# Re-split of the context low-half work between Pool and Vector, hi-first ordering of the expert matmuls, and a reordered hand-over from attention to the expert phase

A Trainium2 kernel in raw Bass, reviewed for correctness before it was run.

## The reference

~~~python
import numpy as np
import jax
import jax.numpy as jnp
def _softmax(x, axis=-1):
    return jax.nn.softmax(x, axis=axis)
def _gelu(x):
    return jax.nn.gelu(x, approximate=True)
def _silu(x):
    return jax.nn.silu(x)
def _sigmoid(x):
    return jax.nn.sigmoid(x)
def _layernorm(x, axis=-1, eps=1e-05):
    m = jnp.mean(x, axis=axis, keepdims=True)
    v = jnp.var(x, axis=axis, keepdims=True)
    return (x - m) / jnp.sqrt(v + eps)
def _scatter_add(tgt, idx, src, axis=0):
    return tgt.at[idx].add(src)
def _segment_sum(src, seg, n):
    return jax.ops.segment_sum(src, seg, n)
kernel_name = 'mk_flamingo_gated_d1_seqx_r4_2f8323'
def setup_inputs(seed: int=0):
    np.random.seed(seed)
    _w = jnp.asarray
    def _rec_inputs():
        import jax
        import jax.numpy as jnp
        _rk = jax.random.key(seed)
        x = -7.109e-05 + 0.9999 * jax.random.normal(jax.random.fold_in(_rk, 1), (16, 128, 1024), jnp.float32)
        _lenS = 128 - jax.random.randint(jax.random.fold_in(_rk, 7), (16,), 0, max(1, 128 // 4) + 1, jnp.int32)
        _lenS2 = 128 - jax.random.randint(jax.random.fold_in(_rk, 8), (16,), 0, max(1, 128 // 4) + 1, jnp.int32)
        _ctx_4096P = jax.random.normal(jax.random.fold_in(_rk, 11), (16, 16, 1024), jnp.float32)
        _ctx_4096c = jax.random.dirichlet(jax.random.fold_in(_rk, 511), 0.3 * jnp.ones((16,), jnp.float32), (16, 128))
        _ctx_4096t = jnp.einsum('bsk,bkd->bsd', _ctx_4096c, _ctx_4096P)
        _ctx_4096t = _ctx_4096t * jax.lax.rsqrt(jnp.mean(jnp.square(_ctx_4096t)) + 1e-12) * 0.953939
        ctx_4096 = -2.6191e-05 + 0.999952 * (_ctx_4096t + 0.3 * jax.random.normal(jax.random.fold_in(_rk, 611), (16, 128, 1024), jnp.float32))
        _g = jax.random.normal(jax.random.fold_in(_rk, 9001), (2, 1), jnp.float32)
        _g = jnp.sign(_g) * jnp.maximum(jnp.abs(_g), 1.0) + (_g == 0) * 1.0
        g_xattn = _g[0]
        g_ffn = _g[1]
        return (x, ctx_4096, g_xattn, g_ffn)
    x, ctx_4096, g_xattn, g_ffn = _rec_inputs()
    def _L0_xattn_setup():
        import jax, jax.numpy as jnp
        import numpy as np
        TEXT_DIM = 1024
        FEATURE_DIM = 1024
        def _xavier_uniform(key, shape):
            fan_in, fan_out = (shape[1], shape[0])
            limit = float(np.sqrt(6.0 / (fan_in + fan_out)))
            return jax.random.uniform(key, shape, jnp.float32, -limit, limit)
        key = jax.random.key(seed)
        k1, k2, k3, k4 = jax.random.split(key, 4)
        text = jax.random.normal(k1, (8, 512, TEXT_DIM), jnp.float32)
        features = jax.random.normal(k2, (8, 144, FEATURE_DIM), jnp.float32)
        Wq = _xavier_uniform(k3, (FEATURE_DIM, TEXT_DIM))
        bq = jnp.zeros((FEATURE_DIM,), jnp.float32)
        Wk = _xavier_uniform(k4, (FEATURE_DIM, FEATURE_DIM))
        bk = jnp.zeros((FEATURE_DIM,), jnp.float32)
        return {'text': text, 'features': features, 'Wq': Wq, 'bq': bq, 'Wk': Wk, 'bk': bk}
    _L0_xattn_all = _L0_xattn_setup()
    _L0_xattn_in = {k: v for k, v in _L0_xattn_all.items() if k in ('Wq', 'bq', 'Wk', 'bk')}
    del _L0_xattn_all
    def _L0_ffn_setup():
        import jax, jax.numpy as jnp
        import numpy as np
        IN_F = 1024
        OUT_F = 1024
        RANK = 8
        NUM_EXPERTS = 64
        TOP_K = 16
        ROUTER_DIM = 16
        ALPHA = 32
        SCALING = ALPHA / TOP_K
        BOTTLENECK = NUM_EXPERTS * RANK
        key = jax.random.key(seed)
        ks = jax.random.split(key, 5)
        x = jax.random.normal(ks[0], (4, 1024, IN_F), dtype=jnp.float32)
        bound_a = float(np.sqrt(6.0 / IN_F))
        A_w = jax.random.uniform(ks[1], (BOTTLENECK, IN_F), jnp.float32, -bound_a, bound_a)
        B_w = jax.random.normal(ks[2], (OUT_F, BOTTLENECK), dtype=jnp.float32) * 0.02
        Wq_w = jax.random.normal(ks[3], (ROUTER_DIM, IN_F), dtype=jnp.float32) * 0.02
        keys = jax.random.normal(ks[4], (NUM_EXPERTS, ROUTER_DIM), dtype=jnp.float32) * 0.01
        return {'x': x, 'A_w': A_w, 'B_w': B_w, 'Wq_w': Wq_w, 'keys': keys}
    _L0_ffn_all = _L0_ffn_setup()
    _L0_ffn_in = {k: v for k, v in _L0_ffn_all.items() if k in ('A_w', 'B_w', 'Wq_w', 'keys')}
    del _L0_ffn_all
    return {'x': x, 'ctx_4096': ctx_4096, 'g_xattn': g_xattn, 'g_ffn': g_ffn, 'L0_xattn_Wq': _L0_xattn_in['Wq'], 'L0_xattn_bq': _L0_xattn_in['bq'], 'L0_xattn_Wk': _L0_xattn_in['Wk'], 'L0_xattn_bk': _L0_xattn_in['bk'], 'L0_ffn_A_w': _L0_ffn_in['A_w'], 'L0_ffn_B_w': _L0_ffn_in['B_w'], 'L0_ffn_Wq_w': _L0_ffn_in['Wq_w'], 'L0_ffn_keys': _L0_ffn_in['keys']}
def reference(x, ctx_4096, g_xattn, g_ffn, L0_xattn_Wq, L0_xattn_bq, L0_xattn_Wk, L0_xattn_bk, L0_ffn_A_w, L0_ffn_B_w, L0_ffn_Wq_w, L0_ffn_keys):
    import jax
    import jax.numpy as jnp
    def _L0_xattn_ref(text, features, Wq, bq, Wk, bk):
        import jax, jax.numpy as jnp
        import numpy as np
        TEXT_DIM = 1024
        FEATURE_DIM = 1024
        def _xavier_uniform(key, shape):
            fan_in, fan_out = (shape[1], shape[0])
            limit = float(np.sqrt(6.0 / (fan_in + fan_out)))
            return jax.random.uniform(key, shape, jnp.float32, -limit, limit)
        Q = jnp.einsum('btx,dx->btd', text, Wq) + bq
        K = jnp.einsum('bpx,dx->bpd', features, Wk) + bk
        scale = 1.0 / jnp.sqrt(jnp.asarray(K.shape[-1], K.dtype))
        scores = jnp.einsum('btd,bpd->btp', Q, K) * scale
        attn = jax.nn.softmax(scores, axis=-1)
        attended = jnp.einsum('btp,bpd->btd', attn, features)
        return attended
    def _L0_ffn_ref(x, A_w, B_w, Wq_w, keys):
        import jax, jax.numpy as jnp
        import numpy as np
        IN_F = 1024
        OUT_F = 1024
        RANK = 8
        NUM_EXPERTS = 64
        TOP_K = 16
        ROUTER_DIM = 16
        ALPHA = 32
        SCALING = ALPHA / TOP_K
        BOTTLENECK = NUM_EXPERTS * RANK
        q = jnp.einsum('bsd,rd->bsr', x, Wq_w)
        scores = jnp.einsum('bsr,er->bse', q, keys)
        top_vals, top_idx = jax.lax.top_k(scores, TOP_K)
        top_w = jax.nn.softmax(top_vals, axis=-1)
        gate = jnp.sum(jax.nn.one_hot(top_idx, NUM_EXPERTS, dtype=top_w.dtype) * top_w[..., None], axis=-2)
        z = jnp.einsum('bsd,nd->bsn', x, A_w)
        z = z.reshape(*z.shape[:-1], NUM_EXPERTS, RANK)
        z_gated = (z * gate[..., None]).reshape(*z.shape[:-2], BOTTLENECK)
        out = jnp.einsum('bsn,on->bso', z_gated, B_w) * SCALING
        return out
    x = x + jnp.tanh(g_xattn[0]) * _L0_xattn_ref(_layernorm(x, axis=-1), ctx_4096, L0_xattn_Wq, L0_xattn_bq, L0_xattn_Wk, L0_xattn_bk)
    x = x + jnp.tanh(g_ffn[0]) * _L0_ffn_ref(_layernorm(x, axis=-1), L0_ffn_A_w, L0_ffn_B_w, L0_ffn_Wq_w, L0_ffn_keys)
    return x
_drawn_inputs = setup_inputs
def setup_inputs(seed=0):
    import zlib
    import numpy as np
    out = dict(_drawn_inputs(seed))
    spreads = {'L0_xattn_bq': (0.0, 0.52), 'L0_xattn_bk': (0.0, 0.8)}
    factors = {}
    for name, (base, spread) in spreads.items():
        noise = np.random.default_rng([zlib.crc32(name.encode()), seed]).standard_normal(out[name].shape)
        drawn = base * np.exp(spread * noise) if base else spread * noise
        out[name] = jnp.asarray(drawn.astype(out[name].dtype))
    for name, factor in factors.items():
        out[name] = (out[name] * factor).astype(out[name].dtype)
    return out
~~~

## The kernel before

This version passed the check below.

Parts that the change does not touch are left out, as marked.

~~~python
import concourse.bass as bass
from concourse import mybir
from contextlib import ExitStack
class SelfSync:
    def __init__(self, eng, sem):
        self.eng, self.sem, self.n = eng, sem, 0
    def restart(self):
        self.eng.sem_clear(self.sem)
        self.n = 0
    def done(self, ins):
        self.n += 1
        ins.then_inc(self.sem, 1)
        self.eng.wait_ge(self.sem, self.n)
def gated_xattn_moe(nc, x, x_t, ctx, ctx_t, smalls, ident_d, wq_d, wk_d, a_t, b_t, router_w, keys_t, out):
    f32, f32r, i32 = mybir.dt.float32, mybir.dt.float32r, mybir.dt.int32
    ALU, ACT, AX = mybir.AluOpType, mybir.ActivationFunctionType, mybir.AxisListType
    P = 128
    T, D = x.shape
    KD = D // P
    GT = 512
    NG = T // GT
    JB = GT // P
    NT = T // P
    H2 = D // 2
    NB = b_t.shape[0]
    KB = NB // P
    NE = keys_t.shape[1]
    RANK = NB // NE
    RD = keys_t.shape[0]
    ZC = NB // 2 + NE // 2
    SCALE = float(D) ** -0.5
    SCALING = 32 / 16
    EPS = 1e-5
    LOW = -3e38
    MAGIC = float(0x5F3759DF)
    x1_d = nc.dram_tensor("x1_scratch", (T, D), f32, kind="Internal").ap()
    ctx_mgr = ExitStack()
    with ctx_mgr:
        def sem(name):
            return ctx_mgr.enter_context(nc.semaphore(name))
        def persistent(name, shape, dt):
            return ctx_mgr.enter_context(nc.sbuf_tensor(name, shape, dt))
        class Region:
            def __init__(self):
                self.stack = ExitStack()
            def tensor(self, name, shape, dt):
                return self.stack.enter_context(nc.sbuf_tensor(name, shape, dt))
# ... lines 48 to 117 left out
        ps = ctx_mgr.enter_context(nc.psum_tensor("ps", [P, 8, 512], f32))
# ... lines 119 to 129 left out
        CD, CP = 3, KD - 3
# ... lines 131 to 144 left out
        POOL_A = (2, 5, 7)
        DVE_A = tuple(k for k in range(KD) if k not in POOL_A)
# ... lines 147 to 155 left out
        def wait_wk_used(eng, n):
            half, k = divmod(n, KD)
            if k == KD - 1:
                eng.wait_ge(mt_done, 8 * (half + 1))
            else:
                eng.wait_ge(wk_used, n - half + 1)
        def f(ap):
            return ap.bitcast(f32)
        @block.sync
        def _(sp):
            def load_wk(n):
                if n >= 2:
                    sp.wait_ge(wk_lo, n - 1)
                    sp.wait_ge(v_acc, n - 1)
                half, k = divmod(n, KD)
                sp.dma_start(wk_raw[:, n % 2, :], wk_d[k * P:(k + 1) * P, half * H2:(half + 1) * H2])\
                    .then_inc(wk_in[n % 2], 16)
            for k in range(KD):
# ... lines 174 to 180 left out
                if k > 0:
                    load_wk(k)
                else:
                    sp.dma_start(ident[:], ident_d).then_inc(ident_in, 16)
            def load_ct(g, h):
# ... lines 186 to 193 left out
            def load_xt(g):
                sp.dma_start(xt[:], x_t[:, bass.ds(g * GT, GT)].rearrange("(k p) t -> p k t", p=P))\
                    .then_inc(xt_in, 16)
            def load_c(g, j):
                sp.dma_start(c_nat[:, j, :], ctx[bass.ds(g * GT + j * P, P), :]).then_inc(c_in[j], 16)
            def load_x(g, j):
                sp.dma_start(x_nat[:, j, :], x[bass.ds(g * GT + j * P, P), :]).then_inc(x_in[j], 16)
            for j in range(JB):
                load_c(0, j)
            load_xt(0)
            sp.wait_ge(v_acc, 2 * KD)
            sp.dma_start(rw[:], router_w).then_inc(rk_in, 16)
            sp.dma_start(kt[:], keys_t).then_inc(rk_in, 16)
            for h in range(2):
                if h == 0:
                    sp.wait_ge(ct_lo, CD)
                sp.wait_ge(ct_pool, (KD // 2 - CD, CP)[h])
                load_ct(1, h)
            for j in range(JB):
                load_x(0, j)
            def group(g, more_ct, between=None):
                if more_ct:
                    for h in range(2):
                        if h == 0:
                            sp.wait_ge(ct_lo, g * CD + 2 * CD)
                        sp.wait_ge(ct_pool, g * CP + (CP + (KD // 2 - CD, CP)[h]))
                        load_ct(g + 2, h)
                sp.wait_ge(sc_done, g * JB + JB)
                load_xt(g + 1)
                for j in range(JB):
                    if j >= 1:
                        sp.wait_ge(x1_st[j - 1], g * 16 + 16)
                        sp.wait_ge(x1_stats, g * JB + j)
                        load_x(g + 1, j - 1)
                    sp.wait_ge(cn_lo, g * JB + (j + 1))
                    load_c(g + 1, j)
                    if between and j == JB - 1:
                        between()
                    sp.wait_ge(x1_done, g * JB + (j + 1))
                    sp.dma_start(x1_d[bass.ds(g * GT + j * P, P), :], x_nat[:, j, :]).then_inc(x1_st[j], 16)
                sp.wait_ge(x1_st[JB - 1], g * 16 + 16)
                sp.wait_ge(x1_stats, g * JB + JB)
                load_x(g + 1, JB - 1)
            def load_x1(t, slot):
                sp.dma_start(x1[slot][:], x1_d[bass.ds(t * P, P), :]).then_inc(x1_in[slot], 16)
            def load_first_weights():
                sp.wait_ge(g_done, NG * KD)
                for h in range(2):
                    if h == 1:
                        load_x1(0, 0)
                    sp.dma_start(at_raw[:, 4 * h:4 * h + 4, :],
                                 a_t[h * H2:(h + 1) * H2, :].rearrange("(k p) n -> p k n", p=P))\
                        .then_inc(a_in[h], 16)
                load_x1(1, 1)
            with sp.Fori(0, NG - 2) as g:
                group(g, True)
            group(NG - 2, False, load_first_weights)
            sp.wait_ge(sc_done, NT)
            for h in range(2):
                sp.dma_start(bt_raw[:, h * (KB // 2):(h + 1) * (KB // 2), :], b_t[h * (NB // 2):(h + 1) * (NB // 2), :].rearrange("(k p) n -> p k n", p=P))\
                    .then_inc(b_in[h], 16)
            load_x1(2, 2)
            load_x1(3, 3)
            def store_out(t, u):
                sp.wait_ge(fin_set, t + 1)
                sp.dma_start(out[bass.ds(t * P, P), :], x1[u][:]).then_inc(out_st[u], 16)
            def next_tile(t, u, n):
                sp.wait_ge(out_st[u], n)
                load_x1(t + 4, u)
            for j in range(JB):
                sp.wait_ge(x1_done, (NG - 1) * JB + j + 1)
                sp.dma_start(x1_d[(NG - 1) * GT + j * P:(NG - 1) * GT + (j + 1) * P, :], x_nat[:, j, :])\
                    .then_inc(x1_st[j], 16)
                store_out(j, j)
                next_tile(j, j, 16)
            for j in range(JB):
                sp.wait_ge(x1_st[j], 16 * NG)
            with sp.Fori(0, 2) as i:
                for w in range(4):
                    store_out(i * 4 + (w + 4), w)
                    next_tile(i * 4 + (w + 4), w, i * 16 + 32)
            for t in range(NT - 4, NT - 1):
                store_out(t, t % 4)
            for h in range(2):
                sp.wait_ge(last_fin, h + 1)
                cols = slice(h * H2, (h + 1) * H2)
                sp.dma_start(out[(NT - 1) * P:NT * P, cols], x1[3][:, cols]).then_inc(out_st[3], 16)
            for u in range(4):
                sp.wait_ge(out_st[u], 16 * (NT // 4 + (u == 3)))
        @block.gpsimd
        def _(pool):
            pool.memset(ones[:], 1.0).then_inc(ones_set, 1)
            def split_ct(g, k):
                pool.wait_ge(ct_hi, g * KD + (k + 1))
                nc.gpsimd.tensor_tensor(ct[:, 1, k, :], ct_raw[:, k, :], f(ct[:, 0, k, :]), ALU.subtract)\
                    .then_inc(ct_pool, 1)
            for n in range(2 * KD):
                pool.wait_ge(wk_hi, n + 1)
                nc.gpsimd.tensor_tensor(wk[:, n % 2, 1, :], wk_raw[:, n % 2, :], f(wk[:, n % 2, 0, :]),
                                        ALU.subtract).then_inc(wk_lo, 1)
                if n - (KD + 2) >= CD:
                    split_ct(0, n - (KD + 2))
            for k in (KD - 2, KD - 1):
                split_ct(0, k)
            def split_c(g, j):
                pool.wait_ge(cn_hi, g * JB + (j + 1))
                nc.gpsimd.tensor_tensor(cn[:, 1, :], c_nat[:, j, :], f(cn[:, 0, :]), ALU.subtract)\
                    .then_inc(cn_lo, 1)
            with pool.Fori(0, NG - 1) as g:
                for k in range(CD, KD):
                    split_ct(g + 1, k)
                for j in range(JB):
                    split_c(g, j)
            for k in POOL_A:
                pool.wait_ge(ar_hi, k + 2)
                nc.gpsimd.tensor_tensor(art[:, 1, k, :, 0:NB // 2],
                                        at_raw[:, k, :].rearrange("p (c n) -> p c n", c=2),
                                        f(art[:, 0, k, :, 0:NB // 2]), ALU.subtract).then_inc(ar_pool, 1)
            split_c(NG - 1, 0)
            for k in range(KB):
                pool.wait_ge(b_hi, k + 1)
                nc.gpsimd.tensor_tensor(bt[:, 1, k, :], bt_raw[:, k, :], f(bt[:, 0, k, :]), ALU.subtract)\
                    .then_inc(b_lo, 1)
            for j in range(1, JB):
                split_c(NG - 1, j)
        @block.scalar
        def _(act):
# ... lines 321 to 341 left out
            for b in range(8):
                evac_mt(0, b)
                if b == 3:
                    split_wk(KD + 1)
            def split_ct(g, k):
                act.wait_ge(ct_in[k // 4], g * 16 + 16)
                nc.scalar.activation(ct[:, 0, k, :], ct_raw[:, k, :], ACT.Copy).then_inc(ct_hi, 1)
# ... lines 349 to 355 left out
            def evac_g(g, i):
                act.wait_ge(g_done, g * KD + (i + 1))
                nc.scalar.activation(gbuf[:, i, :], ps[:, i % 2, :], ACT.Identity, bias=uk[:, i:i + 1])\
                    .then_inc(g_set, 1)
            act.wait_ge(uv_done, 1)
            nc.scalar.activation(uk[:], ps[:, 2, 0:KD + 1], ACT.Copy).then_inc(uk_set, 1)
# ... lines 362 to 372 left out
            def split_c(g, j):
# ... lines 374 to 376 left out
                nc.scalar.activation(cn[:, 0, :], c_nat[:, j, :], ACT.Copy).then_inc(cn_hi, 1)
            def evac_c(g):
                act.wait_ge(sc_done, g * JB + JB)
                nc.scalar.activation(c_bc[:], ps[:, 4, :], ACT.Identity, bias=uk[:, KD:KD + 1]).then_inc(cb_set, 1)
            with act.Fori(0, NG - 1) as g:
                act.wait_ge(g_done, g * KD + KD)
                for k in range(KD):
                    split_ct(g + 1, k)
                evac_c(g)
                split_c(g, 0)
                exp(g, 0)
                for j in range(JB):
# ... lines 389 to 393 left out
                    if j + 1 < JB:
                        split_c(g, j + 1)
            def split_a(k):
                act.wait_ge(a_in[k // 4], 16)
                nc.scalar.activation(art[:, 0, k, :, 0:NB // 2], at_raw[:, k, :].rearrange("p (c n) -> p c n", c=2),
                                     ACT.Copy).then_inc(ar_hi, 1)
            def split_b(k):
                act.wait_ge(b_in[k // (KB // 2)], 16)
                nc.scalar.activation(bt[:, 0, k, :], bt_raw[:, k, :], ACT.Copy).then_inc(b_hi, 1)
            def normalize(t, u, n):
                act.wait_ge(x1_in[u], n)
                nc.scalar.activation(xn[:], x1[u][:], ACT.Identity, bias=ln2[:, 1, bass.ds(t, 1)],
                                     scale=ln2[:, 0, bass.ds(t, 1)]).then_inc(xn_set, 1)
            def split_xt(s):
                for h in range(2):
                    act.wait_ge(xt_done, s * 2 + (h + 1))
                    nc.scalar.activation(xnt[:, 0, 4 * h:4 * h + 4, :].rearrange("p k t -> p (k t)"),
                                         ps[:, 2 + h, :], ACT.Copy).then_inc(xt_hi, 1)
            def split_zt(s, to=zgt):
                act.wait_ge(zt_done, s + 1)
                nc.scalar.activation(to[:, 0, :, :].rearrange("p k t -> p (k t)"), ps[:, 4, :], ACT.Copy)\
                    .then_inc(zt_hi, 1)
            def exp_top(s):
                act.wait_ge(top_done, s + 1)
                nc.scalar.activation(sc[:, 3, :], sc[:, 0, :], ACT.Exp, bias=neg_top[:]).then_inc(e_done, 1)
            last_g = NG - 1
            act.wait_ge(r_done, 1)
            nc.scalar.activation(art[:, 0, :, :, NB // 2:ZC],
                                 ps[:, 1, :].rearrange("p (k c e) -> p k c e", k=KD, c=2), ACT.Copy)\
                .then_inc(ar_hi, 1)
            for k in range(KD // 2):
                split_a(k)
            act.wait_ge(ln2_set, 1)
            normalize(0, 0, 16)
            evac_c(last_g)
            for k in range(KD // 2, KD):
                if k == KD // 2 + 1:
                    split_xt(0)
                split_a(k)
            split_c(last_g, 0)
            normalize(1, 1, 16)
            exp(last_g, 0)
            for k in range(KB):
                split_b(k)
            split_xt(1)
            for s in range(1, JB + 1):
                j = s - 1
                split_at(last_g, j)
                if s == 1:
                    exp_top(0)
                split_zt(s - 1)
                if j + 1 < JB:
                    exp(last_g, j + 1)
                if s + 1 == JB:
                    act.wait_ge(ln2_set, 2)
                normalize(s + 1, (s + 1) % 4, 16 * ((s + 1) // 4 + 1))
                if j + 1 < JB:
                    split_c(last_g, j + 1)
                exp_top(s)
                split_xt(s + 1)
            def tile(s, u, n):
                split_zt(s - 1)
                normalize(s + 1, u, n)
                exp_top(s)
                split_xt(s + 1)
            with act.Fori(0, 2) as i:
                for w in range(4):
                    if w == 2:
                        act.wait_ge(ln2_set, i + 3)
                    tile(i * 4 + (w + 5), (w + 2) % 4, i * 16 + 16 * ((w + 6) // 4 + 1))
            for s in range(NT - 3, NT - 1):
                tile(s, (s + 1) % 4, 16 * ((s + 1) // 4 + 1))
            split_zt(NT - 2)
            exp_top(NT - 1)
            split_zt(NT - 1, zgt_last)
        @block.vector
        def _(dve):
# ... lines 471 to 490 left out
            def add_to_v(n):
# ... lines 492 to 497 left out
                if k == 0:
                    nc.vector.tensor_scalar(vh, raw, bq_c[:, 0:1], None, ALU.mult).then_inc(v_acc, 1)
                else:
                    nc.vector.scalar_tensor_tensor(vh, raw, bq_c[:, k:k + 1], vh, ALU.mult, ALU.add)\
                        .then_inc(v_acc, 1)
# ... lines 503 to 507 left out
            for k in range(KD):
                raw = wq_raw[:, k % 2, :]
                for h in range(2):
                    dve.wait_ge(wq_in[k % 2][h], 16 * (k // 2 + 1))
                    last = nc.vector.bn_stats(bn[:, 6 * h:6 * h + 6], raw[:, h * H2:(h + 1) * H2])
                own.done(last)
                own.done(nc.vector.bn_aggr(mv[:], bn[:]))
                nc.vector.tensor_scalar(neg_mean_w[:, k:k + 1], mv[:, 0:1], -1.0, None, ALU.mult)\
# ... lines 516 to 523 left out
                if k == 0:
                    nc.vector.tensor_scalar(acc_u[:], raw, bk_c[:, 0:1], None, ALU.mult).then_inc(u_acc, 1)
                else:
                    nc.vector.scalar_tensor_tensor(acc_u[:], raw, bk_c[:, k:k + 1], acc_u[:],
                                                   ALU.mult, ALU.add).then_inc(u_acc, 1)
# ... lines 529 to 534 left out
            for b in range(8):
                evac_mt(0, b)
                if b == 3:
                    add_to_v(KD + 1)
            def split_ct(g, k):
                dve.wait_ge(ct_hi, g * KD + (k + 1))
                tt(ct[:, 1, k, :], ct_raw[:, k, :], f(ct[:, 0, k, :]), ALU.subtract).then_inc(ct_lo, 1)
            for n in range(KD + 2, 2 * KD):
                add_to_v(n)
                if n - (KD + 2) < CD:
                    split_ct(0, n - (KD + 2))
            dve.wait_ge(v_acc, 2 * KD)
            nc.vector.tensor_copy(kb_junk[:, 0:1], kb_part[:]).then_inc(uv_ready, 1)
            for b in range(8):
                evac_mt(1, b)
            dve.wait_ge(uv_done, 1)
            own.done(nc.vector.tensor_copy(v_bc[:].rearrange("p (h n) -> p h n", h=2), ps[:, 5:7, :]))
            def c_column(g, j):
                dve.wait_ge(c_in[j], g * 16 + 16)
                if not (isinstance(g, int) and g == 0 and j == 0):
                    dve.wait_ge(c_done, g * JB + j)
                nc.vector.scalar_tensor_tensor(acc_u[:], c_nat[:, j, :], 1.0, v_bc[:], ALU.mult, ALU.mult,
                                               accum_out=c_cols[:, j:j + 1]).then_inc(c_done, 1)
            for j in range(JB):
                c_column(0, j)
            def norm1(g, j):
                dve.wait_ge(x_in[j], g * 16 + 16)
                own.done(row_stats(x_nat[:, j, :]))
# ... lines 563 to 575 left out
            def split_at(g, j):
# ... lines 577 to 579 left out
                own.done(tt(att_scale[:, 1:2], att_scale[:, 0:1], tanh_g[:, 0:1], ALU.mult))
            def add_attended(g, j, bank):
                dve.wait_ge(att_done, g * JB + (j + 1))
                xj = x_nat[:, j, :].rearrange("p (h n) -> p h n", h=2)
                nc.vector.scalar_tensor_tensor(xj, ps[:, bank:bank + 2, :], att_scale[:, 1:2], xj,
                                               ALU.mult, ALU.add).then_inc(x1_done, 1)
                dve.wait_ge(x1_done, g * JB + (j + 1))
                row_stats(x_nat[:, j, :], mv2[:, j, :]).then_inc(x1_stats, 1)
                dve.wait_ge(x1_stats, g * JB + (j + 1))
            def norm2(g, j, n):
                rstd_of(mv2[:, j:j + n, 1], n)
                own.done(nc.vector.tensor_copy(ln2[:, 0, bass.ds(g * JB + j, n)], rs[:, 0, 0:n]))
                last = nc.vector.scalar_tensor_tensor(ln2[:, 1, bass.ds(g * JB + j, n)], mv2[:, j:j + n, 0], -1.0,
                                                      rs[:, 0, 0:n], ALU.mult, ALU.mult)
                if j + n == JB:
                    last.then_inc(ln2_set, 1)
                    dve.wait_ge(ln2_set, g + 1)
                else:
                    own.done(last)
            dve.wait_ge(tanh_done, 1)
            for j in range(2):
                norm1(0, j)
            with dve.Fori(0, NG - 1) as g:
                own.restart()
                for k in range(CD):
                    split_ct(g + 1, k)
                softmax_head(g, 0)
                for j in range(JB):
                    if j == JB - 1:
                        norm2(g, 0, JB - 1)
                    if j >= 1:
                        c_column(g + 1, j - 1)
                    split_at(g, j)
                    if j + 1 < JB:
                        softmax_head(g, j + 1)
                    if j < 2:
                        norm1(g, j + 2)
                    else:
                        norm1(g + 1, j - 2)
                    if j == JB - 1:
                        c_column(g + 1, j)
                    add_attended(g, j, 5)
                norm2(g, JB - 1, 1)
            own.restart()
            def split_a(k):
                dve.wait_ge(ar_hi, k + 2)
                tt(art[:, 1, k, :, 0:NB // 2], at_raw[:, k, :].rearrange("p (c n) -> p c n", c=2),
                   f(art[:, 0, k, :, 0:NB // 2]), ALU.subtract).then_inc(ar_lo, 1)
            def split_xt(s):
                for h in range(2):
                    dve.wait_ge(xt_hi, s * 2 + (h + 1))
                    tt(xnt[:, 1, 4 * h:4 * h + 4, :].rearrange("p k t -> p (k t)"), ps[:, 2 + h, :],
                       f(xnt[:, 0, 4 * h:4 * h + 4, :]).rearrange("p k t -> p (k t)"), ALU.subtract)\
                        .then_inc(xt_lo, 1)
            def split_zt(s, to=zgt):
                dve.wait_ge(zt_hi, s + 1)
                tt(to[:, 1, :, :].rearrange("p k t -> p (k t)"), ps[:, 4, :],
                   f(to[:, 0, :, :]).rearrange("p k t -> p (k t)"), ALU.subtract).then_inc(zt_lo, 1)
            def gates(s, u, bank=0):
                dve.wait_ge(z_done, s + 1)
                own.done(nc.vector.tensor_copy(sc[:, 0, :].rearrange("p (c e) -> p c e", c=2),
                                               ps[:, bank:bank + 2, NB // 2:ZC]))
                own.done(nc.vector.max(top8[:, 0:8], sc[:, 0, :]))
                nc.vector.tensor_scalar(neg_top[:], top8[:, 0:1], -1.0, None, ALU.mult).then_inc(top_done, 1)
# ... lines 644 to 649 left out
                nc.vector.tensor_tensor(
                    zg[:].rearrange("p (c e r) -> p c e r", c=2, r=RANK),
                    ps[:, bank:bank + 2, 0:NB // 2].rearrange("p c (e r) -> p c e r", r=RANK),
                    gate[:].rearrange("p (c e) -> p c e", c=2).unsqueeze(3).to_broadcast([P, 2, NE // 2, RANK]),
                    ALU.mult).then_inc(zg_set, 1)
# ... lines 655 to 657 left out
            def finish(s, u):
                dve.wait_ge(o_done, s + 1)
                xu = x1[u][:].rearrange("p (h n) -> p h n", h=2)
                nc.vector.scalar_tensor_tensor(xu, ps[:, 5:7, :], gate_scale[:, u:u + 1], xu, ALU.mult, ALU.add)\
                    .then_inc(fin_set, 1)
            last_g = NG - 1
            dve.wait_ge(ar_hi, 1)
            tt(art[:, 1, :, :, NB // 2:ZC], ps[:, 1, :].rearrange("p (k c e) -> p k c e", k=KD, c=2),
               f(art[:, 0, :, :, NB // 2:ZC]), ALU.subtract).then_inc(ar_lo, 1)
            for k in DVE_A:
                if k == DVE_A[4]:
                    split_xt(0)
                split_a(k)
            softmax_head(last_g, 0)
            norm1(last_g, 2)
            split_xt(1)
            gates(0, 0, 5)
            norm1(last_g, 3)
            for s in range(1, JB + 1):
                j = s - 1
                split_at(last_g, j)
                split_zt(s - 1)
                if j + 1 < JB:
                    softmax_head(last_g, j + 1)
                add_attended(last_g, j, 2)
                gates(s, s % 4)
                split_xt(s + 1)
                finish(s - 1, (s - 1) % 4)
            norm2(last_g, 0, JB)
            def tile(s, u):
                split_zt(s - 1)
                gates(s, u)
                split_xt(s + 1)
                finish(s - 1, (u - 1) % 4)
            with dve.Fori(0, 2) as i:
                own.restart()
                for w in range(4):
                    tile(i * 4 + (w + 5), (w + 1) % 4)
            own.restart()
            for s in range(NT - 3, NT - 1):
                tile(s, s % 4)
            split_zt(NT - 2)
            gates(NT - 1, 3)
            split_zt(NT - 1, zgt_last)
            finish(NT - 2, 2)
            for h in range(2):
                dve.wait_ge(last_o, h + 1)
# ... lines 705 to 708 left out
        def _(pe):
            HILO = ((0, 0), (0, 1), (1, 0))
# ... lines 711 to 713 left out
            for p in range(2):
                for k in range(KD):
                    n = p * KD + k
                    pe.wait_ge(wk_lo, n + 1)
                    for b in range(8):
                        h, j = divmod(b, 4)
                        if p == 0 and j == 0:
                            pe.wait_ge(wq_lo, 2 * k + h + 1)
                        if p == 1 and k == 0:
                            pe.wait_ge(mt_lo, b + 1)
                        for q, (a, c) in enumerate(HILO):
                            last = nc.tensor.matmul(ps[:, b, :], wk[:, n % 2, a, j * P:(j + 1) * P],
                                                    wq[:, c, k, h * H2:(h + 1) * H2],
                                                    start=(k == 0 and q == 0), stop=(k == KD - 1 and q == 2))
                        if k == KD - 1:
                            last.then_inc(mt_done, 1)
                    if k < KD - 1:
                        last.then_inc(wk_used, 1)
            def g_chunk(g, i):
                if not isinstance(g, int) or g > 0:
                    pe.wait_ge(g_set, g * KD + (i - 1))
                elif i >= 2:
                    pe.wait_ge(g_set, i - 1)
                else:
                    pe.wait_ge(mt_lo, 8 + i + 1)
                for k in range(KD):
                    if i == 0:
                        if k < CD:
                            pe.wait_ge(ct_lo, g * CD + (k + 1))
                        else:
                            pe.wait_ge(ct_pool, g * CP + (k - CD + 1))
                        if isinstance(g, int) and g == 0 and k >= 4:
                            pe.wait_ge(mt_lo, 8 + (k - 4) + 1)
                    for q, (a, c) in enumerate(HILO):
                        last = nc.tensor.matmul(ps[:, i % 2, :], mt[:, a, k, i * P:(i + 1) * P], ct[:, c, k, :],
                                                start=(k == 0 and q == 0), stop=(k == KD - 1 and q == 2))
                last.then_inc(g_done, 1)
            g_chunk(0, 0)
            pe.wait_ge(uv_ready, 1)
            pe.wait_ge(ones_set, 1)
            pe.wait_ge(mt_lo, 16)
            for i in range(KD):
                nc.tensor.matmul(ps[:, 2, i:i + 1], acc_u[:, i * P:(i + 1) * P], ones[:, 0:1], start=True, stop=True)
            nc.tensor.matmul(ps[:, 2, KD:KD + 1], ones[:], kb_part[:], start=True, stop=True)
            for h in range(2):
                last = nc.tensor.matmul(ps[:, 5 + h, :], ones[:], v_bc[:, h * H2:(h + 1) * H2], start=True, stop=True)
            last.then_inc(uv_done, 1)
            for i in range(1, KD):
                g_chunk(0, i)
            pe.wait_ge(ident_in, 16)
            def scores(g):
                pe.wait_ge(xt_in, g * 16 + 16)
                pe.wait_ge(g_set, g * KD + KD)
                for j in range(JB):
                    cols = slice(j * P, (j + 1) * P)
                    for k in range(KD):
                        nc.tensor.matmul(ps[:, 7, cols], xt[:, k, cols], gbuf[:, k, cols],
                                         start=(k == 0), stop=(k == KD - 1))
                    pe.wait_ge(c_done, g * JB + (j + 1))
                    nc.tensor.matmul(ps[:, 4, cols], c_cols[:, j:j + 1].to_broadcast([P, P]), ident[:],
                                     start=True, stop=True).then_inc(sc_done, 1)
            def transpose_probs(g, j):
                pe.wait_ge(exp_done, g * JB + (j + 1))
                nc.tensor.transpose(ps[:, 7, j * P:(j + 1) * P], probs[:, j % 2, :], ident[:]).then_inc(at_done, 1)
            def attend(g, j, bank):
                pe.wait_ge(at_lo, g * JB + (j + 1))
                pe.wait_ge(cn_lo, g * JB + (j + 1))
                for h in range(2):
                    for q, (a, c) in enumerate(HILO):
                        last = nc.tensor.matmul(ps[:, bank + h, :], at[:, a, :], cn[:, c, h * H2:(h + 1) * H2],
                                                start=(q == 0), stop=(q == 2))
                last.then_inc(att_done, 1)
            with pe.Fori(0, NG - 1) as g:
                scores(g)
                g_chunk(g + 1, 0)
                for j in range(JB):
# ... lines 790 to 793 left out
                    attend(g, j, 5)
                    if j + 1 < JB:
                        g_chunk(g + 1, 2 * j + 2)
            pe.wait_ge(rk_in, 32)
            pe.wait_ge(g_set, NG * KD)
            for k in range(KD):
                last = nc.tensor.matmul(ps[:, 1, k * NE:(k + 1) * NE], rw[:, k * P:(k + 1) * P], kt[:],
                                        start=True, stop=True)
            last.then_inc(r_done, 1)
            scores(NG - 1)
            def transpose_x(s):
                pe.wait_ge(xn_set, s + 1)
                for h in range(2):
                    for k in range(4):
                        c = 4 * h + k
                        last = nc.tensor.transpose(ps[:, 2 + h, k * P:(k + 1) * P], xn[:, c * P:(c + 1) * P], ident[:])
                    last.then_inc(xt_done, 1)
            def experts_in(s, ks=range(KD), first=False, bank=0):
                for k in ks:
                    if k % 4 == 0:
                        pe.wait_ge(xt_lo, s * 2 + (k // 4 + 1))
                    if first:
                        if k in POOL_A:
                            pe.wait_ge(ar_pool, POOL_A.index(k) + 1)
                        else:
                            pe.wait_ge(ar_lo, DVE_A.index(k) + 2)
                    for q, (a, c) in enumerate(HILO):
                        for h in range(2):
                            last = nc.tensor.matmul(ps[:, bank + h, 0:ZC], xnt[:, a, k, :], art[:, c, k, h, :],
                                                    start=(k == 0 and q == 0), stop=(k == KD - 1 and q == 2))
                if ks[-1] == KD - 1:
                    last.then_inc(z_done, 1)
            def transpose_z(s):
                pe.wait_ge(zg_set, s + 1)
                for k in range(KB):
                    last = nc.tensor.transpose(ps[:, 4, k * P:(k + 1) * P], zg[:, k * P:(k + 1) * P], ident[:])
                last.then_inc(zt_done, 1)
            def experts_out(s, ks=range(KB), first=False):
                if ks[0] == 0:
                    pe.wait_ge(zt_lo, s + 1)
                    if first:
                        pe.wait_ge(b_lo, KB)
                    else:
                        pe.wait_ge(fin_set, s)
                for k in ks:
                    for q, (a, c) in enumerate(HILO):
                        for h in range(2):
                            last = nc.tensor.matmul(ps[:, 5 + h, :], zgt[:, a, k, :], bt[:, c, k, h * H2:(h + 1) * H2],
                                                    start=(k == 0 and q == 0), stop=(k == KB - 1 and q == 2))
                if ks[-1] == KB - 1:
                    last.then_inc(o_done, 1)
            last_g = NG - 1
            transpose_x(0)
            experts_in(0, first=True, bank=5)
            transpose_x(1)
            transpose_probs(last_g, 0)
            for s in range(1, JB + 1):
                j = s - 1
                experts_in(s, range(KD // 2))
                if s == 1:
                    transpose_z(0)
                pe.wait_ge(xt_lo, s * 2 + 2)
                attend(last_g, j, 2)
                experts_in(s, range(KD // 2, KD))
                pe.wait_ge(x1_done, last_g * JB + j + 1)
                transpose_x(s + 1)
                experts_out(s - 1, first=(s == 1))
                if j + 1 < JB:
                    transpose_probs(last_g, j + 1)
                transpose_z(s)
            with pe.Fori(JB + 1, NT - 1) as s:
                experts_in(s)
                transpose_x(s + 1)
                experts_out(s - 1)
                transpose_z(s)
            experts_in(NT - 1)
            experts_out(NT - 2, range(KB - 1))
            transpose_z(NT - 1)
            experts_out(NT - 2, range(KB - 1, KB))
            pe.wait_ge(zt_lo, NT)
            pe.wait_ge(fin_set, NT - 1)
            for h in range(2):
                for k in range(KB):
                    for q, (a, c) in enumerate(HILO):
                        last = nc.tensor.matmul(ps[:, 5 + h, :], zgt_last[:, a, k, :],
                                                bt[:, c, k, h * H2:(h + 1) * H2], start=(k == 0 and q == 0), stop=(k == KB - 1 and q == 2))
                last.then_inc(last_o, 1)
def kernel(x, ctx_4096, g_xattn, g_ffn, L0_xattn_Wq, L0_xattn_bq, L0_xattn_Wk, L0_xattn_bk,
           L0_ffn_A_w, L0_ffn_B_w, L0_ffn_Wq_w, L0_ffn_keys):
    import numpy as np
    import concourse.bacc as bacc
    from concourse.bass_utils import run_bass_kernel_spmd
    B, S, D = x.shape
# ... lines 887 to 897 left out
    arrays = {k: np.ascontiguousarray(v) for k, v in arrays.items()}
    nc = bacc.Bacc("TRN2", target_bir_lowering=False, num_devices=1)
    args = [nc.dram_tensor(f"in_{k}", v.shape, mybir.dt.from_np(v.dtype), kind="ExternalInput").ap()
            for k, v in arrays.items()]
    out = nc.dram_tensor("out_x", (B * S, D), mybir.dt.float32, kind="ExternalOutput").ap()
# ... lines 903 to 906 left out
~~~

## The change

The change shortens stalls around the hand-over from the attention groups to the expert tiles. Pool now computes the first five low halves of the context and Vector the last three. The expert-in and final expert-out matmuls consume the high halves as soon as ScalarE has written them, and wait for the low halves only before the terms that use them. The first normalisation, its transposes and the x1 load move earlier, the last group's scores are split around the first transpose, and one row-statistics step moves later.

~~~diff
--- before.py
+++ after.py
@@ -204,20 +204,20 @@
             sp.wait_ge(v_acc, 2 * KD)
             sp.dma_start(rw[:], router_w).then_inc(rk_in, 16)
             sp.dma_start(kt[:], keys_t).then_inc(rk_in, 16)
             for h in range(2):
-                if h == 0:
+                sp.wait_ge(ct_pool, (KD // 2, CP)[h])
+                if h == 1:
                     sp.wait_ge(ct_lo, CD)
-                sp.wait_ge(ct_pool, (KD // 2 - CD, CP)[h])
                 load_ct(1, h)
             for j in range(JB):
                 load_x(0, j)
             def group(g, more_ct, between=None):
                 if more_ct:
                     for h in range(2):
-                        if h == 0:
+                        sp.wait_ge(ct_pool, g * CP + (CP + (KD // 2, CP)[h]))
+                        if h == 1:
                             sp.wait_ge(ct_lo, g * CD + 2 * CD)
-                        sp.wait_ge(ct_pool, g * CP + (CP + (KD // 2 - CD, CP)[h]))
                         load_ct(g + 2, h)
                 sp.wait_ge(sc_done, g * JB + JB)
                 load_xt(g + 1)
                 for j in range(JB):
@@ -237,11 +237,10 @@
             def load_x1(t, slot):
                 sp.dma_start(x1[slot][:], x1_d[bass.ds(t * P, P), :]).then_inc(x1_in[slot], 16)
             def load_first_weights():
                 sp.wait_ge(g_done, NG * KD)
+                load_x1(0, 0)
                 for h in range(2):
-                    if h == 1:
-                        load_x1(0, 0)
                     sp.dma_start(at_raw[:, 4 * h:4 * h + 4, :],
                                  a_t[h * H2:(h + 1) * H2, :].rearrange("(k p) n -> p k n", p=P))\
                         .then_inc(a_in[h], 16)
                 load_x1(1, 1)
@@ -290,18 +289,16 @@
             for n in range(2 * KD):
                 pool.wait_ge(wk_hi, n + 1)
                 nc.gpsimd.tensor_tensor(wk[:, n % 2, 1, :], wk_raw[:, n % 2, :], f(wk[:, n % 2, 0, :]),
                                         ALU.subtract).then_inc(wk_lo, 1)
-                if n - (KD + 2) >= CD:
+                if 0 <= n - (KD + 2) < CP:
                     split_ct(0, n - (KD + 2))
-            for k in (KD - 2, KD - 1):
-                split_ct(0, k)
             def split_c(g, j):
                 pool.wait_ge(cn_hi, g * JB + (j + 1))
                 nc.gpsimd.tensor_tensor(cn[:, 1, :], c_nat[:, j, :], f(cn[:, 0, :]), ALU.subtract)\
                     .then_inc(cn_lo, 1)
             with pool.Fori(0, NG - 1) as g:
-                for k in range(CD, KD):
+                for k in range(CP):
                     split_ct(g + 1, k)
                 for j in range(JB):
                     split_c(g, j)
             for k in POOL_A:
@@ -420,23 +417,23 @@
             act.wait_ge(r_done, 1)
             nc.scalar.activation(art[:, 0, :, :, NB // 2:ZC],
                                  ps[:, 1, :].rearrange("p (k c e) -> p k c e", k=KD, c=2), ACT.Copy)\
                 .then_inc(ar_hi, 1)
-            for k in range(KD // 2):
-                split_a(k)
             act.wait_ge(ln2_set, 1)
             normalize(0, 0, 16)
-            evac_c(last_g)
-            for k in range(KD // 2, KD):
+            for k in range(KD):
+                if k == KD // 2 - 1:
+                    split_xt(0)
                 if k == KD // 2 + 1:
-                    split_xt(0)
+                    evac_c(last_g)
                 split_a(k)
             split_c(last_g, 0)
             normalize(1, 1, 16)
             exp(last_g, 0)
             for k in range(KB):
+                if k == KB // 2:
+                    split_xt(1)
                 split_b(k)
-            split_xt(1)
             for s in range(1, JB + 1):
                 j = s - 1
                 split_at(last_g, j)
                 if s == 1:
@@ -540,10 +537,12 @@
                 dve.wait_ge(ct_hi, g * KD + (k + 1))
                 tt(ct[:, 1, k, :], ct_raw[:, k, :], f(ct[:, 0, k, :]), ALU.subtract).then_inc(ct_lo, 1)
             for n in range(KD + 2, 2 * KD):
                 add_to_v(n)
-                if n - (KD + 2) < CD:
+                if n - (KD + 2) >= CP:
                     split_ct(0, n - (KD + 2))
+            for k in (KD - 2, KD - 1):
+                split_ct(0, k)
             dve.wait_ge(v_acc, 2 * KD)
             nc.vector.tensor_copy(kb_junk[:, 0:1], kb_part[:]).then_inc(uv_ready, 1)
             for b in range(8):
                 evac_mt(1, b)
@@ -600,9 +599,9 @@
             for j in range(2):
                 norm1(0, j)
             with dve.Fori(0, NG - 1) as g:
                 own.restart()
-                for k in range(CD):
+                for k in range(CP, KD):
                     split_ct(g + 1, k)
                 softmax_head(g, 0)
                 for j in range(JB):
                     if j == JB - 1:
@@ -664,16 +663,15 @@
             dve.wait_ge(ar_hi, 1)
             tt(art[:, 1, :, :, NB // 2:ZC], ps[:, 1, :].rearrange("p (k c e) -> p k c e", k=KD, c=2),
                f(art[:, 0, :, :, NB // 2:ZC]), ALU.subtract).then_inc(ar_lo, 1)
             for k in DVE_A:
-                if k == DVE_A[4]:
+                if k == DVE_A[2]:
                     split_xt(0)
                 split_a(k)
             softmax_head(last_g, 0)
             norm1(last_g, 2)
             split_xt(1)
             gates(0, 0, 5)
-            norm1(last_g, 3)
             for s in range(1, JB + 1):
                 j = s - 1
                 split_at(last_g, j)
                 split_zt(s - 1)
@@ -682,8 +680,10 @@
                 add_attended(last_g, j, 2)
                 gates(s, s % 4)
                 split_xt(s + 1)
                 finish(s - 1, (s - 1) % 4)
+                if s == 1:
+                    norm1(last_g, 3)
             norm2(last_g, 0, JB)
             def tile(s, u):
                 split_zt(s - 1)
                 gates(s, u)
@@ -737,12 +737,12 @@
                 else:
                     pe.wait_ge(mt_lo, 8 + i + 1)
                 for k in range(KD):
                     if i == 0:
-                        if k < CD:
-                            pe.wait_ge(ct_lo, g * CD + (k + 1))
+                        if k < CP:
+                            pe.wait_ge(ct_pool, g * CP + (k + 1))
                         else:
-                            pe.wait_ge(ct_pool, g * CP + (k - CD + 1))
+                            pe.wait_ge(ct_lo, g * CD + (k - CP + 1))
                         if isinstance(g, int) and g == 0 and k >= 4:
                             pe.wait_ge(mt_lo, 8 + (k - 4) + 1)
                     for q, (a, c) in enumerate(HILO):
                         last = nc.tensor.matmul(ps[:, i % 2, :], mt[:, a, k, i * P:(i + 1) * P], ct[:, c, k, :],
@@ -760,14 +760,17 @@
             last.then_inc(uv_done, 1)
             for i in range(1, KD):
                 g_chunk(0, i)
             pe.wait_ge(ident_in, 16)
-            def scores(g):
-                pe.wait_ge(xt_in, g * 16 + 16)
-                pe.wait_ge(g_set, g * KD + KD)
-                for j in range(JB):
+            def scores(g, js=range(JB)):
+                if js[0] == 0:
+                    pe.wait_ge(xt_in, g * 16 + 16)
+                    pe.wait_ge(g_set, g * KD + (KD - 1))
+                for j in js:
                     cols = slice(j * P, (j + 1) * P)
                     for k in range(KD):
+                        if j == 0 and k == KD - 1:
+                            pe.wait_ge(g_set, g * KD + KD)
                         nc.tensor.matmul(ps[:, 7, cols], xt[:, k, cols], gbuf[:, k, cols],
                                          start=(k == 0), stop=(k == KD - 1))
                     pe.wait_ge(c_done, g * JB + (j + 1))
                     nc.tensor.matmul(ps[:, 4, cols], c_cols[:, j:j + 1].to_broadcast([P, P]), ident[:],
@@ -799,30 +802,34 @@
             for k in range(KD):
                 last = nc.tensor.matmul(ps[:, 1, k * NE:(k + 1) * NE], rw[:, k * P:(k + 1) * P], kt[:],
                                         start=True, stop=True)
             last.then_inc(r_done, 1)
-            scores(NG - 1)
             def transpose_x(s):
                 pe.wait_ge(xn_set, s + 1)
                 for h in range(2):
                     for k in range(4):
                         c = 4 * h + k
                         last = nc.tensor.transpose(ps[:, 2 + h, k * P:(k + 1) * P], xn[:, c * P:(c + 1) * P], ident[:])
                     last.then_inc(xt_done, 1)
-            def experts_in(s, ks=range(KD), first=False, bank=0):
-                for k in ks:
-                    if k % 4 == 0:
-                        pe.wait_ge(xt_lo, s * 2 + (k // 4 + 1))
-                    if first:
-                        if k in POOL_A:
-                            pe.wait_ge(ar_pool, POOL_A.index(k) + 1)
-                        else:
-                            pe.wait_ge(ar_lo, DVE_A.index(k) + 2)
+            def experts_in(s, halves=(0, 1), first=False, bank=0):
+                for half in halves:
                     for q, (a, c) in enumerate(HILO):
-                        for h in range(2):
-                            last = nc.tensor.matmul(ps[:, bank + h, 0:ZC], xnt[:, a, k, :], art[:, c, k, h, :],
-                                                    start=(k == 0 and q == 0), stop=(k == KD - 1 and q == 2))
-                if ks[-1] == KD - 1:
+                        if q == 0:
+                            pe.wait_ge(xt_hi, s * 2 + (half + 1))
+                        if q == 2:
+                            pe.wait_ge(xt_lo, s * 2 + (half + 1))
+                        for k in range(half * KD // 2, (half + 1) * KD // 2):
+                            if first and q == 0:
+                                pe.wait_ge(ar_hi, k + 2)
+                            if first and q == 1:
+                                if k in POOL_A:
+                                    pe.wait_ge(ar_pool, POOL_A.index(k) + 1)
+                                else:
+                                    pe.wait_ge(ar_lo, DVE_A.index(k) + 2)
+                            for h in range(2):
+                                last = nc.tensor.matmul(ps[:, bank + h, 0:ZC], xnt[:, a, k, :], art[:, c, k, h, :],
+                                                        start=(k == 0 and q == 0), stop=(k == KD - 1 and q == 2))
+                if halves[-1] == 1:
                     last.then_inc(z_done, 1)
             def transpose_z(s):
                 pe.wait_ge(zg_set, s + 1)
                 for k in range(KB):
@@ -842,20 +849,22 @@
                                                     start=(k == 0 and q == 0), stop=(k == KB - 1 and q == 2))
                 if ks[-1] == KB - 1:
                     last.then_inc(o_done, 1)
             last_g = NG - 1
+            scores(last_g, range(JB - 1))
             transpose_x(0)
+            scores(last_g, range(JB - 1, JB))
             experts_in(0, first=True, bank=5)
             transpose_x(1)
             transpose_probs(last_g, 0)
             for s in range(1, JB + 1):
                 j = s - 1
-                experts_in(s, range(KD // 2))
+                experts_in(s, (0,))
                 if s == 1:
                     transpose_z(0)
                 pe.wait_ge(xt_lo, s * 2 + 2)
                 attend(last_g, j, 2)
-                experts_in(s, range(KD // 2, KD))
+                experts_in(s, (1,))
                 pe.wait_ge(x1_done, last_g * JB + j + 1)
                 transpose_x(s + 1)
                 experts_out(s - 1, first=(s == 1))
                 if j + 1 < JB:
@@ -869,13 +878,15 @@
             experts_in(NT - 1)
             experts_out(NT - 2, range(KB - 1))
             transpose_z(NT - 1)
             experts_out(NT - 2, range(KB - 1, KB))
-            pe.wait_ge(zt_lo, NT)
+            pe.wait_ge(zt_hi, NT)
             pe.wait_ge(fin_set, NT - 1)
             for h in range(2):
-                for k in range(KB):
-                    for q, (a, c) in enumerate(HILO):
+                for q, (a, c) in enumerate(HILO):
+                    if h == 0 and q == 2:
+                        pe.wait_ge(zt_lo, NT)
+                    for k in range(KB):
                         last = nc.tensor.matmul(ps[:, 5 + h, :], zgt_last[:, a, k, :],
                                                 bt[:, c, k, h * H2:(h + 1) * H2], start=(k == 0 and q == 0), stop=(k == KB - 1 and q == 2))
                 last.then_inc(last_o, 1)
 def kernel(x, ctx_4096, g_xattn, g_ffn, L0_xattn_Wq, L0_xattn_bq, L0_xattn_Wk, L0_xattn_bk,
~~~

## The check

The check is the build for the chip, then a run in the instruction-level simulator with its race detector on. The run must end, and the outputs must be finite and agree with the reference within bounds. The ways it can end:

A. it passes
B. a data race: two accesses to the same memory (SBUF, PSUM or DRAM) that nothing orders, a PSUM bank conflict among them
C. a semaphore race: a wait that different increments can meet, or an increment or clear that is not ordered with a wait and can change what the wait sees
D. deadlock or hang: instructions wait on each other for ever, whether the build finds the cycle, the simulator stops, or the run times out
E. NaN or inf turns up in an output or on the way
F. wrong values: finite, but they differ from the reference by more than the check allows
G. a read of memory that was never written or still holds another tile's data, or an access out of bounds
H. the build refuses the kernel: no space, an operand or instruction that the hardware rules do not allow, or a check of the builder such as low-precision accumulation
I. the chip stops the program with an error

## The review, before the run

Sizes: KD=8, NG=4, JB=4, NT=16, CD=3, CP=5, POOL_A=(2,5,7), DVE_A=(0,1,3,4,6).

**Context split, safe.**
- Pool writes k=0..4 at n=10..14, giving five `ct_pool` increments. Vector writes k=5 at n=15, then 6 and 7, giving three `ct_lo`.
- `g_chunk` matches: `ct_pool, g * CP + (k + 1)` for k<5, otherwise `ct_lo, g * CD + (k - CP + 1)`.
- Refill of `ct_raw` half 0 needs Pool 0..3 (`KD // 2`). Half 1 needs Pool's fifth and all three of Vector's. Group trips add g*5+5 and g*3+3 correctly.
- No new cycle appears in setup. `load_wk` already waited on both `wk_lo` and `v_acc`, so moving k=0..2 from Vector to Pool keeps the same dependence.
- `ct_pool >= 5` no longer implies Pool's n=15 `wk` split. That matters only if `x_nat` overlays `wk_raw`. The allocation is not shown.

**Scores, safe.** k=7 of j=0 is the first to need the eighth `g_set`, and it is waited for there. In the last group `evac_c` still waits for `sc_done` 16, so reads of banks 4 and 7 follow all four columns.

**Progress, safe.** `transpose_x(0)` needs `normalize(0)`, which needs `r_done`, `ln2_set` 1 and `x1_in[0]`. None of these depends on scores j=3. ScalarE's `split_xt(0)` then `evac_c` follows PE's order. `split_xt(1)` between `split_b` steps needs `transpose_x(1)`, which follows `experts_in(0, first=True, bank=5)` on PE, and none of the waits of these two needs a `split_b`.

**Final tile, safe.** `zt_hi` 16 precedes q=0 and q=1, `zt_lo` 16 precedes q=2, and `fin_set` 15 frees banks 5 and 6. The start and stop flags fall on the first and last matmul issued.

**`norm1(last_g, 3)`, safe.** It now runs at s=1, before `softmax_head(last_g, 3)` at s=3 and before `add_attended` changes that row.

**`experts_in` for s>=1, safe.** For s>=2, banks 0 and 1 are released by `transpose_z(s-1)`, which waits for `zg_set`; at s=1, bank 0 is released by `g_set` 32. At s=1 the router's bank 1 is covered by the `ar_lo` waits of tile 0. Both `xt_lo` halves are still waited for before `transpose_x(s+1)` overwrites banks 2 and 3.

**`experts_in(0, first=True, bank=5)`, least trusted.** It writes banks 5 and 6. Their previous reader is Vector's `add_attended(g, j, 5)` at g=2, j=3, which reads `ps[:, bank:bank + 2, :]`.
- Before the change, the first matmul waited for `xt_lo` 1. Vector signals that after its group loop, so the read was ordered.
- Now q=0 waits only for `xt_hi` 1 and `ar_hi` k+2, both signalled by ScalarE. The first Vector wait, `ar_lo` 2, comes at q=1, after eight matmuls have written both banks.

Other routes from that Vector read to q=0 do not close the gap:
- `c_done` 16 comes from `c_column(g + 1, j)`, which Vector issues just before `add_attended(2, 3)`.
- `normalize(0)` waits for `ln2_set` 1, which is group 0. Group 2 raises it to 3.
- `x1_in[0]` and `a_in` come from `load_first_weights`, which SP issues at j=3 before `sp.wait_ge(x1_done, 12)`. The SP has then seen only `x1_stats` 11, which is row 2.
- `r_done`, `xt_done` and `g_set` 32 come from PE and ScalarE, and the Vector progress that they carry stops short of `add_attended(2, 3)`.
- Inside the loop, `at_lo` orders `attend(2, 3)` after the read for j=2, never j=3.

Timing would usually put the Vector read first, but no semaphore does. The Trainium skill's PSUM page says the hardware does not arbitrate between TensorE and VectorE on one bank and quadrant, so an edge is required. A happens-before detector reports the unordered write against the read.

A second suspicion of the same kind is that `xt_done` 2 now precedes scores j=3. If `xnt` overlays `xt` or `gbuf`, `split_xt(0)` would overwrite live operands.

Chances: A 20, B 71, C 2, D 3, E 0.5, F 2, G 0.5, H 0.5, I 0.5.

Forecast: B

## The result

The version failed with a data race.

~~~text
PsumBankConflict: PSUM bank conflict (core 0): PE WRITE(ps) and the earlier DVE READ(ps) both use PSUM bank 5, partitions 0-31, and nothing orders them: the earlier instruction is DVE instruction #506 and engine PE is only synchronized with DVE instructions through #505. Two engines may not access one 2048-byte PSUM bank within the same 32-partition quadrant at the same time, reads included and whether or not their bytes overlap (here partitions 0-127 on DVE and 0-127 on PE): the bank is one single-ported RAM per partition and the hardware does not arbitrate. On trn2 the NEFF runs to completion and NRT reports TRAINIUM_NC_ERROR_TYPE_PSUM_COLLISION (NRT_EXEC_COMPLETED_WITH_ERR, code 1004), a colliding read can return corrupted data and a colliding Activation or DVE write is mostly dropped; measured for every pairing of a PE write, an Activation read or write and a DVE read or write in one block, clean across quadrants and across banks. Order the two with a semaphore wait, or put them on different banks. (neuron-cc's scheduler fences such pairs, in a pass concourse does not run; Tile serializes the accesses to each PSUM bank.)
Prior Instruction I-1654 : DVE TensorScalarPtr wait:S[att_done]>=R[DVE_tmp_1613] out=[dt.float32@x_nat_set+3072:[[4096, 128], [1, 1024]]] in=[dt.float32@ps_set+2560:[[4096, 128], [1, 1024]], dt.float32@att_scale_set+1:[[2, 128], [1, 1]], dt.float32@x_nat_set+3072:[[4096, 128], [1, 1024]]] op0=AluOpType.mult reverse0=False op1=AluOpType.add reverse1=False apply_transpose=False is_tensor_scalar_addr=False is_scalar_tensor_tensor=True is_tensor_tensor_scan=False negate_second_output=False  update:S[x1_done]++1
Current Instruction I-3349 :  PE Matmult wait:S[ar_hi]>=2 out=[dt.float32@ps_set+2560:[[4096, 128], [1, 288]]] in=[dt.float32r@art_set:[[9216, 128], [1, 288]], dt.float32r@xnt_set:[[2048, 128], [1, 128]]] start_tensor_calc=True stop_tensor_calc=False tile_size=(128, 128) tile_position=(0, 0) 
~~~

## The repair

A later version passed the same check. Against the failing version:

~~~diff
--- before.py
+++ after.py
@@ -847,18 +847,19 @@
                         for h in range(2):
                             last = nc.tensor.matmul(ps[:, 5 + h, :], zgt[:, a, k, :], bt[:, c, k, h * H2:(h + 1) * H2],
                                                     start=(k == 0 and q == 0), stop=(k == KB - 1 and q == 2))
                 if ks[-1] == KB - 1:
                     last.then_inc(o_done, 1)
             last_g = NG - 1
             scores(last_g, range(JB - 1))
             transpose_x(0)
             scores(last_g, range(JB - 1, JB))
+            pe.wait_ge(x1_done, last_g * JB)
             experts_in(0, first=True, bank=5)
             transpose_x(1)
             transpose_probs(last_g, 0)
             for s in range(1, JB + 1):
                 j = s - 1
                 experts_in(s, (0,))
                 if s == 1:
                     transpose_z(0)
                 pe.wait_ge(xt_lo, s * 2 + 2)
~~~

## Why

The expert-in matmuls of tile 0 run with `experts_in(0, first=True, bank=5)`, so they write PSUM banks 5 and 6. The last earlier users of those banks are the attend matmuls of the group loop and Vector's read of them in `add_attended(g, j, 5)`. That read takes `ps[:, bank:bank + 2, :]`.

In the version before the change, the first matmul of tile 0 waited for `xt_lo` 1 and for `ar_lo` 2, both from Vector and both after its group loop. Vector increments `xt_lo` in `split_xt(0)`, which it reaches only after its group loop. `add_attended` itself waits for `x1_done`, so every earlier read was finished by then. Those waits were there for the low halves of `xnt` and `art`, and each also released banks 5 and 6.

The change issues the terms of one half by `q`. At q=0 PE now waits only for `pe.wait_ge(xt_hi, s * 2 + (half + 1))` and `pe.wait_ge(ar_hi, k + 2)`. ScalarE increments both, and, as the message confirms, neither shows that Vector has read the banks in the last trip. The first Vector wait in `experts_in` is `ar_lo` at q=1, after 4 values of k times 2 halves, which is eight matmuls.

The message fits this exactly:
- The PE matmul waits for `S[ar_hi]>=2` and writes at `ps_set+2560`, which is 5 * 512, with 288 columns (ZC = 256 + 32). That is q=0, k=0, h=0.
- The Vector instruction reads 1024 columns at `ps_set+2560` and writes `x_nat_set+3072`. Since 3072 is 3 * 1024, this is j=3 of an `add_attended` on bank 5, so it belongs to the group loop.
- The reads of j=3 in trips 0 and 1 are ordered, because PE waits for `at_lo` of the next group afterwards. The open one is g=2.

PE is said to be synchronised through Vector #505. In `scores(last_g, range(JB - 1, JB))` PE waits for `c_done` 16. `c_column(g + 1, j)` at g=2, j=3 gives that count, and it stands just before `add_attended(g, j, 5)`. That #505 is this `c_column` is inferred from the code order.

The repair is one line, `pe.wait_ge(x1_done, last_g * JB)`, placed before `experts_in(0, first=True, bank=5)`. The scalar_tensor_tensor that reads the banks itself increments `x1_done`. 3 * 4 = 12 is the increment of g=2, j=3, so the wait ends only when that read is complete. It covers bank 6 as well, because one instruction reads both banks.

This is a cure, since it adds the missing edge from reader to writer. It adds no cycle: the twelfth increment needs `att_done` 12, which PE issued earlier in its own stream. The hi-first order is kept.

Nothing else differs between the two versions. The new split of the context between Pool and Vector, the divided scores, the moved `norm1` and `evac_c`, and the final tile's order on `zt_hi` stand unchanged in a version that passed, so none of them is the fault.

The evidence does not settle how often the two accesses would really meet in time. The report is about missing order, not observed overlap.

## On a chip

Harm is possible on a chip: the Trainium skill's page "PSUM — Partial Sum Buffer" says a TensorE write and a VectorE read of one bank and quadrant at the same time raise an error, and the colliding read mostly gets wrong data. The tool message also names the error, and says that a colliding read can return corrupted data. Whether the two would overlap in this kernel depends on timing that no run shown measures.

## The review in hindsight

The forecast was right, and it named the buffer, the reader and the writer that the tool reported. The deciding step was to ask who last read banks 5 and 6 and what the replaced wait had ordered: "Before the change, the first matmul waited for `xt_lo` 1."

It then closed the other routes with counts. Its remark that `c_done` 16 is signalled just before `add_attended(2, 3)` agrees with the tool's "only synchronized with DVE instructions through #505".

The "second suspicion", that `split_xt(0)` might overwrite live operands if `xnt` overlaid `xt` or `gbuf`, was left open because the allocation lines are not printed. The repaired version keeps that order and passed, so the check found no such fault. The same holds for the remark about `x_nat` overlaying `wk_raw`.

## What to carry to other kernels

When a wait is moved later or swapped for an earlier signal from another engine, list everything the old wait ordered, not only the data it was named for. A wait for an operand can also be what releases the destination PSUM bank. For each matmul that starts a group, find the last reader of its bank and a semaphore whose count shows that this read is complete, for example one that this reader increments on completion, or that its engine increments after waiting for that completion. If no wait that is left follows that reader's completion (a wait on the reader's engine can be met before the read, as `c_done` 16 was here), add a wait on the reader's own count.
